# A change to a kernel

A Trainium2 kernel in Tile for eight cores. Each change is traced through the code before it is run; then its result is given, and at the end why.

## The kernel

This version passes the check below.

~~~python
import numpy as np
import ml_dtypes
from concourse import mybir, bass, libnrt
import concourse.tile as tile
dt = mybir.dt
AF = mybir.ActivationFunctionType
ALU = mybir.AluOpType
BF = dt.bfloat16
F32 = dt.float32
AX = mybir.AxisListType
KS = [[0, 1, 2, 18, 19, 0], [3, 4, 5, 15, 16, 17], [6, 7, 8, 12, 13, 14], [8, 9, 10, 10, 11, 12]]
HOME = {}
for _b in range(4):
    for _s in range(6):
        HOME.setdefault(KS[_b][_s], (_b, _s))
WCOLS = list(range(0, 34)) + list(range(94, 128))
NW = 68
NX = 192
def _xc(slot):
    return 32 * slot - (10 if slot > 2 else 0)
def input_shard_spec():
    return {"x": (("core_a", "core_b", "hbm"), None, None, None)}
def _to_rank0(arm):
    rank = arm.logical % 8
    phys = libnrt.logical_to_physical_core_id(arm.logical - rank, arm.node_id_4, trn_type="TRN2")
    mask = libnrt.get_dma_mask_from_physical(arm.pa.phys, phys)
    pa = libnrt.PhysicalAddress.from_phys(phys)
    return rank, phys, mask, pa.rid, pa.pnc
def _reflect(d):
    P = np.zeros((128, 128))
    for a in range(128):
        s = a + d
        s = -s if s < 0 else (254 - s if s > 127 else s)
        P[a, s] = 1
    return P
def _blur(n):
    g = np.exp(-0.5 * np.arange(-4, 5, dtype=np.float64) ** 2)
    g /= g.sum()
    B = np.zeros((n, n))
    for a in range(n):
        for t in range(9):
            B[a, min(max(a + t - 4, 0), n - 1)] += g[t]
    return B
def _consts():
    bf = lambda a: np.ascontiguousarray(a).astype(ml_dtypes.bfloat16)
    f32 = lambda a: np.ascontiguousarray(a).astype(np.float32)
    om = 2 * np.pi / 128
    k = np.arange(20)
    h = np.arange(128)
    al = om * np.outer(k, h + 0.5) + np.pi / 4
    be = om * np.outer(k, h + 0.5)
    A = np.stack([np.stack([np.cos(al) @ _reflect(i - 1), np.sin(al) @ _reflect(i - 1)]) for i in range(3)])
    A = A.transpose(1, 2, 0, 3).reshape(120, 128).T.reshape(64, 2 * 120)
    c1 = np.concatenate([np.concatenate([A, A], 0), np.zeros((128, 16))], 1)
    k2s = np.array(list(range(20)) + [0])
    Bm = np.stack([np.stack([(np.cos(be) @ _reflect(j - 1))[k2s], -(np.sin(be) @ _reflect(j - 1))[k2s]]) for j in range(3)])
    c2 = Bm.transpose(3, 1, 0, 2).reshape(128, 126)
    rep = np.zeros((128, 96))
    rep[0:32] = np.tile(np.eye(32), (1, 3))
    eye3 = np.zeros((128, 32))
    eye3[0:96] = np.tile(np.eye(32), (3, 1))
    blobA = np.concatenate([c2, rep, eye3], 1)
    sc = 2 * np.cos(om * (k[:, None] + k[None]) / 2 + np.pi / 4) * 0.5 / 16384
    cs = np.zeros((4, 32, NX))
    for b in range(4):
        for sl in range(6):
            cs[b, :, _xc(sl) : _xc(sl) + 21] = sc[KS[b][sl]][k2s]
    cs = cs.reshape(128, NX)
    maskg = np.zeros((4, 32, 25))
    for i in range(3):
        for c in range(32):
            maskg[i, c, 3 * (c // 4) + i] = 1
    maskg[1, :, 24] = 1
    blk = np.repeat(np.eye(4), 32, 0)
    blobF = np.concatenate([np.eye(128)[:, 0:72], cs, maskg.reshape(128, 25), blk], 1)
    Bt = _blur(32).T
    Bc = np.zeros((3, 32, 8, 3, 4))
    for g in range(3):
        Bc[g, :, :, g, :] = Bt.reshape(32, 8, 4)
    Bc = Bc.reshape(96, 96)
    Bb = _blur(8).T
    KB = np.zeros((8, 3, 4, 3, 2, 8, 2))
    for g in range(3):
        for a in range(4):
            KB[:, g, a, g, a // 2, :, a % 2] = Bb
    KB = KB.reshape(96, 96)
    mask = (np.abs(np.fft.fftfreq(128)) <= 0.25) * 1.0
    G = _blur(128)
    k21 = np.arange(21)
    a21 = om * np.outer(k21, h)
    cw = (np.cos(a21) @ G.T) * mask
    sw = (np.sin(a21) @ G.T) * mask
    bw = np.zeros((20, 2, 2, NW))
    bw[:, 0, 0] = cw[:20][:, WCOLS]
    bw[:, 0, 1] = -sw[:20][:, WCOLS]
    bw[:, 1, 0] = -sw[1:21][:, WCOLS]
    bw[:, 1, 1] = -cw[1:21][:, WCOLS]
    bw = bw.reshape(20, 4 * NW)
    ch = np.cos(a21) @ G.T
    sh = np.sin(a21) @ G.T
    E = np.zeros((2, 64, 2, 2, 64))
    for i2 in range(2):
        for q, t in enumerate((ch, sh)):
            E[q, 21 * i2 : 21 * i2 + 21, :, i2, :] = t.reshape(21, 64, 2).transpose(0, 2, 1)
    E = E.reshape(128, 256)
    blobB = np.zeros((128, 256 + 192 + 96 + 4 * NW))
    blobB[:, 0:256] = E
    blobB[0:96, 256:352] = Bc
    blobB[0:96, 352:448] = -Bc
    blobB[0:96, 448:544] = KB
    blobB[0:20, 544:] = bw
    return dict(c1=bf(c1), blobA=bf(blobA), blobF=f32(blobF), blobB=bf(blobB))
def kernel(tc, ins, outs):
    nc = tc.nc
    out = outs[0]
    K = {n: nc.inline_tensor(a, name="cst_" + n) for n, a in _consts().items()}
    def load(pool, name, eng, dtype):
        t = pool.tile(list(K[name].shape), dtype, name="t_" + name)
        eng.dma_start(out=t[:], in_=K[name][:, :])
        return t
    def zero(eng, ap):
        eng.memset(ap.bitcast(F32), 0.0)
    with tc.sbuf_pool(name="sb", bufs=1) as sb, tc.psum_pool(name="ps", bufs=1) as ps, tc.manual_schedule():
        def bank(name):
            return ps.tile([128, 512], F32, name=name, tag="bk", bufs=7)
        xt = sb.tile([128, 16, 2, 128], BF, name="xt")
        xsrc = ins["x"][:, :, :, :].flatten().rearrange("(g p f) -> p g f", p=128, f=256)
        XC = ((0, 4), (4, 4), (8, 4), (12, 2), (14, 2))
        def loadx(q, eng):
            p0, np_ = XC[q]
            eng.dma_start(out=xt[:, p0 : p0 + np_].rearrange("p g r w -> p g (r w)"), in_=xsrc[:, p0 : p0 + np_])
        bnp = sb.tile([72, 4], BF, name="bnp")
        def loadbn(n, nm, eng):
            eng.dma_start(out=bnp[:, n : n + 1], in_=ins["L0_conv_bn_" + nm][:].rearrange("(p f) -> p f", f=1))
        loadx(0, nc.sync)
        c1t = load(sb, "c1", nc.scalar, BF)
        loadbn(3, "var", nc.sync)
        loadx(1, nc.scalar)
        loadx(2, nc.sync)
        cwt = sb.tile([72, 32], BF, name="cwt")
        nc.sync.dma_start(out=cwt[:], in_=ins["L0_conv_conv_w"][:, :])
        loadx(3, nc.sync)
        loadx(4, nc.sync)
        blobF = load(sb, "blobF", nc.sync, F32)
        blobA = load(sb, "blobA", nc.sync, BF)
        loadbn(0, "gamma", nc.gpsimd)
        loadbn(2, "mean", nc.gpsimd)
        loadbn(1, "beta", nc.gpsimd)
        lam = sb.tile([32, 3], BF, name="lam")
        nc.gpsimd.dma_start(out=lam[:, 0:1], in_=ins["L0_conv_lamb_l"][:].rearrange("(p f) -> p f", f=1))
        nc.gpsimd.dma_start(out=lam[:, 2:3], in_=ins["L0_conv_inside_all"][:, :, :].rearrange("c a b -> c (a b)"))
        nc.gpsimd.dma_start(out=lam[:, 1:2], in_=ins["L0_conv_lamb_h"][:].rearrange("(p f) -> p f", f=1))
        c1, c2, rep, eye3 = c1t[:], blobA[:, 0:126], blobA[0:32, 126:222], blobA[0:96, 222:254]
        idn, csc, maskg, blkm = blobF[0:72, 0:72], blobF[:, 72:264], blobF[0:96, 264:289], blobF[:, 289:293]
        W = [sb.tile([128, 32, 3, 20], BF, name=f"W{hf}") for hf in range(2)]
        w1 = ins["L1_conv_w1"][:, :, :, :]
        for hf, runs in enumerate((((0, 0, 3), (1, 0, 3), (2, 0, 3), (3, 0, 3)), ((0, 0, 2), (1, 0, 3), (2, 0, 3), (3, 1, 2)))):
            for b, s0, ns in runs:
                k0 = KS[b][3 * hf + s0]
                nc.sync.dma_start(
                    out=W[hf][32 * b : 32 * b + 32, :, s0 : s0 + ns, :].rearrange("p o s k -> p o (s k)"),
                    in_=w1[:, :, k0 : k0 + ns, :].rearrange("i o s k -> i o (s k)"),
                )
        blobB = load(sb, "blobB", nc.sync, BF)
        E, BcT, KB, bw = blobB[:, 0:256], blobB[0:96, 256:448], blobB[0:96, 448:544], blobB[0:20, 544:]
        ones = sb.tile([128, 128], BF, name="ones")
        nc.vector.memset(ones[:], 1.0)
        zz = sb.tile([128, 512], BF, name="zz")
        zero(nc.vector, zz[:])
        dum = sb.tile([1, 1], F32, name="dum")
        nc.vector.memset(dum[:], 0.0)
        VR = [[sb.tile([128, 8, NW], BF, name=f"VR{h}_{r}") for r in range(1, 8)] for h in range(2)]
        def zero_vr(h):
            for r in range(7):
                zero(nc.vector, VR[h][r][:].rearrange("p u w -> p (u w)"))
        zero_vr(0)
        nc.scalar.activation(dum[:], dum[:], AF.Sqrt)
        bnf = sb.tile([72, 2], F32, name="bnf")
        nc.vector.tensor_scalar(bnf[:, 0:1], bnp[:, 3:4], 1e-5, None, ALU.add)
        nc.scalar.activation(bnf[:, 1:2], bnf[:, 0:1], AF.Sqrt)
        sc = sb.tile([72, 2], F32, name="sc")
        nc.vector.reciprocal(sc[:, 0:1], bnf[:, 1:2])
        prod = sb.tile([96, 3, 25], F32, name="prod")
        nc.gpsimd.memset(prod[:], 0.0)
        pooled = sb.tile([33, 96], F32, name="pooled")
        nc.gpsimd.memset(pooled[32:33, :], 1.0)
        T = [sb.tile([20, 16 * 21 + 24], BF, name=f"T{h}") for h in range(2)]
        for h in range(2):
            nc.gpsimd.memset(T[h][:, 0 : 16 * 21 + 1 : 21], 0.0)
            nc.gpsimd.memset(T[h][:, 16 * 21 + 1 :], 0.0)
        NY = 8
        ya = [sb.tile([128, nr, 128], BF, name=f"ya{n}") for n, nr in enumerate((4, 6, 6, 4, 6, 6))]
        ysb = [sb.tile([128, 16, 128], BF, name=f"y{c}") for c in range(NY)]
        def zero_y(y):
            nc.gpsimd.memset(y[:].bitcast(F32)[:, :, 17:47], 0.0)
        for y in ya[0:2]:
            zero_y(y)
        warmup = ps.tile([128, 512], F32, name="warmup", tag="wu", bufs=1)
        def warm(n, w=512):
            for _ in range(n):
                nc.tensor.matmul(warmup[:, 0:w], ones[:], zz[:, 0:w], start=True, stop=True)
        Uf = sb.tile([128, 3840 + 32], BF, name="U")
        zero(nc.vector, Uf[:, 3840:3872])
        U = Uf[:, 0:3840].rearrange("p (c k i m) -> p c k i m", c=2, k=20, i=3)
        warm(5)
        def rows(q, e0, e1):
            p0, np_ = XC[q]
            pu = [bank(f"pu{q}_{i2}") for i2 in range(2)]
            for a in range(np_):
                for r in range(2):
                    for i2 in range(2):
                        sl = slice(64 * i2, 64 * i2 + 64)
                        nc.tensor.matmul(pu[i2][:, 120 * a : 120 * a + 120], xt[sl, p0 + a, r, :], c1[sl, 120 * r : 120 * r + 120], start=r == 0, stop=r == 1)
            for i2, eng in enumerate((e0, e1)):
                m0 = 2 * p0 + i2
                dst = U.rearrange("p c k i m -> p (c k i) m")[:, :, m0 : m0 + 2 * np_ - 1 : 2].rearrange("p f a -> p a f")
                src = pu[i2][:, 0 : 120 * np_].rearrange("p (a f) -> p a f", a=np_)
                if eng is nc.scalar:
                    nc.scalar.copy(dst, src)
                else:
                    eng.tensor_copy(dst, src)
        cw2 = sb.tile([72, 33], F32, name="cw2")
        rows(0, nc.vector, nc.scalar)
        rows(1, nc.vector, nc.scalar)
        nc.gpsimd.tensor_tensor(sc[:, 0:1], sc[:, 0:1], bnp[:, 0:1], ALU.mult)
        nc.gpsimd.tensor_tensor(sc[:, 1:2], sc[:, 0:1], bnp[:, 2:3], ALU.mult)
        nc.gpsimd.tensor_scalar(cw2[:, 0:32], cwt[:], sc[:, 0:1], None, ALU.mult)
        nc.gpsimd.tensor_tensor(cw2[:, 32:33], bnp[:, 1:2], sc[:, 1:2], ALU.subtract)
        rows(2, nc.vector, nc.scalar)
        rows(3, nc.vector, nc.scalar)
        rows(4, nc.scalar, nc.scalar)
        nc.scalar.activation(dum[:], bnf[0:1, 1:2], AF.Tanh)
        cscm = sb.tile([128, NX, 4], F32, name="cscm")
        nc.gpsimd.tensor_tensor(
            cscm[:],
            csc.rearrange("p (x o) -> p x o", o=1).broadcast_to([128, NX, 4]),
            blkm.rearrange("p (o b) -> p o b", o=1).broadcast_to([128, NX, 4]),
            ALU.mult,
        )
        ptb = bank("ptb")
        nc.tensor.transpose(ptb[0:33, 0:72], cw2[:], idn)
        nc.tensor.matmul(ptb[0:96, 72:75], rep, lam[:], start=True, stop=True)
        cwT = sb.tile([33, 72], F32, name="cwT")
        nc.vector.tensor_copy(cwT[:], ptb[0:33, 0:72])
        pv = sb.tile([96, 3], F32, name="pv")
        nc.vector.tensor_copy(pv[:], ptb[0:96, 72:75])
        pm = bank("pm")
        nc.tensor.matmul(pm[0:32, 0:96], U[:, 0, 0, 1, :], ones[:, 0:96], start=True, stop=True)
        c0 = float(np.float32(np.cos(np.pi / 4)).astype(ml_dtypes.bfloat16))
        nc.vector.tensor_scalar(pooled[0:32, :], pm[0:32, 0:96], 1.0 / (16384.0 * c0), None, ALU.mult)
        Zs = sb.tile([96, 20, 3, 21], BF, name="Zs")
        def columns(n):
            Z = bank(f"Z{n}")
            for u in range(5):
                for c in range(2):
                    nc.tensor.matmul(
                        Z[:, 63 * u : 63 * u + 63],
                        Uf[:, 96 * (20 * c + (10 + 5 * n + u) % 20) : 96 * (20 * c + (10 + 5 * n + u) % 20) + 128],
                        c2[:, 63 * c : 63 * c + 63],
                        start=c == 0,
                        stop=c == 1,
                    )
            dst = Zs[:, 5 * n : 5 * n + 5].rearrange("p s j k -> p (s j k)")
            if n == 0:
                nc.vector.tensor_copy(dst, Z[0:96, 0:315])
            else:
                nc.scalar.copy(dst, Z[0:96, 0:315])
        al = sb.tile([96, 3], F32, name="al")
        nc.vector.scalar_tensor_tensor(al[:, 0:1], pv[:, 2:3], 1.0, pv[:, 0:1], ALU.add, ALU.mult)
        ma = sb.tile([96, 24], F32, name="ma")
        nc.vector.tensor_scalar(ma[:], maskg[:, 0:24], al[:, 0:1], None, ALU.mult)
        nc.gpsimd.tensor_scalar(prod[:, 1, 24:25], pv[:, 1:2], 1.0, maskg[:, 24:25], ALU.add, ALU.mult)
        nc.gpsimd.tensor_tensor(al[:, 1:2], pv[:, 2:3], pv[:, 0:1], ALU.mult)
        nc.gpsimd.tensor_scalar(al[:, 2:3], al[:, 1:2], -1.0, maskg[:, 24:25], ALU.mult, ALU.mult)
        Dc = sb.tile([96, 32], BF, name="Dc")
        nc.gpsimd.tensor_scalar(Dc[:], eye3, al[:, 2:3], None, ALU.mult)
        columns(0)
        pf = bank("pf")
        nc.tensor.matmul(pf[0:96, 0:72], pooled[:], cwT[:], start=True, stop=True)
        th = sb.tile([96, 72], F32, name="th")
        nc.scalar.activation(th[:], pf[0:96, 0:72], AF.Tanh)
        columns(1)
        nc.vector.tensor_tensor(
            prod[:, :, 0:24],
            th[:].rearrange("p (x j) -> p j x", j=3),
            ma[:].rearrange("p (o x) -> p o x", o=1).broadcast_to([96, 3, 24]),
            ALU.mult,
        )
        f = sb.tile([96, 3], F32, name="f")
        nc.vector.tensor_reduce(f[:], prod[:], AX.X, ALU.add)
        columns(2)
        D = sb.tile([96, 3, 32], BF, name="D")
        nc.vector.tensor_tensor(
            D[:],
            f[:].rearrange("p (j o) -> p j o", o=1).broadcast_to([96, 3, 32]),
            eye3.rearrange("p (o m) -> p o m", o=1).broadcast_to([96, 3, 32]),
            ALU.mult,
        )
        columns(3)
        warm(2)
        nc.gpsimd.tensor_copy(W[1][0:32, :, 2, :], W[0][0:32, :, 0, :])
        nc.gpsimd.tensor_copy(W[1][96:128, :, 0, :], W[0][96:128, :, 2, :])
        WC = [sb.tile([128, 3, n, 32], BF, name=f"WC{j}") for j, n in enumerate((11, 9))]
        for wc, m0, n in ((WC[0], 0, 11), (WC[1], 11, 9)):
            nc.scalar.copy(wc[:], W[0][:, :, :, m0 : m0 + n].rearrange("p o s k -> p s k o"))
        for y in ya[2:] + ysb[0:6]:
            zero_y(y)
        X = bank("X")
        for runs in (
            ((0, 10, 3), (0, 13, 3), (0, 16, 3), (0, 18, 2)),
            ((3, 8, 3), (3, 5, 3), (3, 2, 3), (2, 0, 1)),
            (None, None, None, (3, 0, 3)),
        ):
            for j in range(3):
                for b, run in enumerate(runs):
                    if run is None:
                        continue
                    s0, z0, ns = run
                    x0 = _xc(s0)
                    o = X[32 * b : 32 * b + 32, x0 : x0 + 32 * ns].rearrange("p (s k) -> p s k", s=ns)[:, :, 0:21]
                    nc.tensor.matmul(o, D[:, j], Zs[:, z0 : z0 + ns, j], start=j == 0, stop=j == 2)
                    if b == 0 and j == 1:
                        nc.tensor.matmul(o[:, 10 - z0, 0:21:20], Dc[:], Zs[:, 10, 1, 0:21:20], start=False, stop=False)
        warm(1)
        S = [sb.tile([128, 6, n, 4], BF, name=f"S{n}") for n in (11, 10)]
        def scale(dst, x0, ns, n):
            xs = X[:, x0 : x0 + 32 * ns].rearrange("p (s k o) -> p s k o", s=ns, o=1)[:, :, 0:n]
            cs = cscm[:, x0 : x0 + 32 * ns, :].rearrange("p (s k) b -> p s k b", s=ns)[:, :, 0:n]
            nc.vector.tensor_tensor(dst, xs.broadcast_to([128, ns, n, 4]), cs, ALU.mult)
        scale(S[0][:], 0, 6, 11)
        scale(S[1][:, 0:3], 11, 3, 10)
        scale(S[1][:, 3:6], 86, 3, 10)
        P = [bank(f"P{hf}") for hf in range(2)]
        Pv = [P[hf][0:96, 0:168].rearrange("p (l s b) -> p l s b", l=21, s=2) for hf in range(2)]
        AB = sb.tile([96, 2, 42, 4], BF, name="AB")
        n = 0
        for part, hf in ((0, 0), (1, 0), (0, 1), (1, 1)):
            w = 11 - part
            for u in range(w):
                m = u + ((11, 0)[hf] if part else (0, 10)[hf])
                for cg in range(3):
                    s = 5 - cg if hf else cg
                    i0 = w * s + u
                    rhs = S[part][:, s, u, :]
                    rhs = bass.AP(rhs.tensor, rhs.offset, [list(rhs.ap[0]), [4 * (6 * w - 1 - 2 * i0), 2], [1, 4]])
                    if hf:
                        wt = W[1][:, :, s - 3, m % 20]
                    elif m % 20 < 11:
                        wt = WC[0][:, s, m % 20, :]
                    else:
                        wt = WC[1][:, s, m - 11, :]
                    nc.tensor.matmul(Pv[hf][32 * cg : 32 * cg + 32, m], wt, rhs, start=True, stop=True)
                n += 1
                if n in (2, 5, 8, 14, 26, 32):
                    nc.tensor.matmul(warmup[96:128, :], ones[:, 0:32], zz[:], start=True, stop=True)
            if part:
                dst = AB[:, :, 21 * hf : 21 * hf + 21].rearrange("p s l b -> p l s b")
                if hf == 0:
                    nc.scalar.copy(dst, Pv[hf])
                else:
                    nc.vector.tensor_copy(dst, Pv[hf])
        zero_vr(1)
        pb = bank("pb")
        pbv = pb[0:96, 0:168].rearrange("p (l b) -> p l b", b=4)
        nc.tensor.matmul(pbv, BcT[:, 0:96], AB[:, 1], start=True, stop=False)
        nc.tensor.matmul(pbv, BcT[:, 0:96], AB[:, 1, ::-1, :], start=False, stop=False)
        nc.tensor.matmul(pbv, BcT[:, 0:96], AB[:, 0], start=False, stop=False)
        nc.tensor.matmul(pbv, BcT[:, 96:192], AB[:, 0, ::-1, :], start=False, stop=True)
        G0 = sb.tile([96, 168], BF, name="G0")
        nc.scalar.copy(G0[:], pb[0:96, 0:168])
        warm(4)
        G1 = sb.tile([96, 168], BF, name="G1")
        with tc.collective(replica_groups=[list(range(8))], shared_outs=[G1[:]], sems=1) as cc:
            (recv,) = cc.sems
            cc.remote_dma_broadcast_einops(G1[:], G0[:], remote_sem=recv, rearrange="R (S a) c -> S (R a) c")
            cc.wait_inc(recv, 16, acquire=[G1[:]])
        for y in ysb[6:]:
            zero_y(y)
        pTs = []
        for hh in range(2):
            pT = bank(f"pT{hh}")
            for kk in range(10):
                b, s = HOME[10 * hh + kk]
                cg, hf = (s, 0) if s < 3 else (5 - s, 1)
                o = 84 * hf + b
                nc.tensor.matmul(pT[0:20, 32 * kk : 32 * kk + 32], G1[:, o : o + 77 : 4], KB[:, 32 * cg : 32 * cg + 32], start=True, stop=True)
            pTs.append(pT)
        warm(2)
        for h in range(2):
            for hh in range(2):
                d = T[h][:, 0:336].rearrange("p (n k) -> p n k", k=21)[:, :, 1 + 10 * hh : 11 + 10 * hh]
                src = pTs[hh][0:20, 0:320].rearrange("p (k n) -> p n k", k=10)[:, 16 * h : 16 * h + 16]
                if hh == 0:
                    nc.vector.tensor_copy(d, src)
                else:
                    nc.scalar.copy(d, src)
        vpieces = ((0, 2, "v"), (2, 3, "s"), (5, 3, "s"), (8, 2, "s"), (10, 3, "s"), (13, 3, "v"))
        V = [sb.tile([128, un, NW], BF, name=f"V{u0}") for u0, un, _ in vpieces]
        def half(n):
            u0, un, eng = vpieces[n]
            pV = bank(f"pV{u0}")
            for u in range(un):
                for sh in range(2):
                    for q in range(2):
                        a = 42 * ((u0 + u) % 8) + 1 - sh
                        nc.tensor.matmul(pV[64 * q : 64 * q + 64, NW * u : NW * u + NW], T[u0 // 8][:, a : a + 64], bw[:, (2 * sh + q) * NW : (2 * sh + q + 1) * NW], start=sh == 0, stop=sh == 1)
            src = pV[:, 0 : NW * un]
            dst = V[n][:].rearrange("p u w -> p (u w)")
            if eng == "v":
                nc.vector.tensor_copy(dst, src)
            else:
                nc.scalar.copy(dst, src)
        oflat = out[:, :, :, :].flatten().rearrange("(b g p f) -> p b g f", b=8, p=128, f=256)
        def image_rows(v, y, row, eng):
            un = v.shape[1]
            py = bank("py")
            pyv = py[:, 0 : 2 * un * NW].rearrange("p (u r w) -> p u r w", u=un, r=2)
            for r in range(2):
                nc.tensor.matmul(pyv[:, :, r], E[:, 128 * r : 128 * r + 128], v, start=True, stop=True)
            yr = y[:, row : row + 2 * un, :]
            yr = bass.AP(yr.tensor, yr.offset, [list(yr.ap[0]), [128, 2 * un], [94, 2], [1, 34]])
            src = pyv.rearrange("p u r (c w) -> p (u r) c w", c=2)
            if eng == "v":
                nc.vector.tensor_copy(yr, src)
            else:
                nc.scalar.copy(yr, src)
        def store(y, lo, hi, g):
            nc.sync.dma_start(out=oflat[:, lo:hi, g, :], in_=y[:].rearrange("p (b r) w -> p b (r w)", r=2))
        for n in range(4):
            half(n)
        image_rows(V[0][:], ya[0], 0, "v")
        store(ya[0], 0, 2, 0)
        image_rows(V[1][:], ya[1], 0, "s")
        store(ya[1], 2, 5, 0)
        image_rows(V[2][:], ya[2], 0, "v")
        store(ya[2], 5, 8, 0)
        half(4)
        half(5)
        image_rows(V[3][:], ya[3], 0, "s")
        store(ya[3], 0, 2, 1)
        image_rows(V[4][:], ya[4], 0, "v")
        store(ya[4], 2, 5, 1)
        image_rows(V[5][:], ya[5], 0, "s")
        store(ya[5], 5, 8, 1)
        with tc.collective(replica_groups=[list(range(8))], shared_outs=[VR[h][r][:] for h in range(2) for r in range(7)], sems=14) as cc:
            for arm in tc.SwitchCoreId([mybir.EngineType.Pool], n=256):
                rank, phys, mask, rid, pnc = _to_rank0(arm)
                if rank == 0:
                    cc.wait_entry_barrier(synchronizes=[])
                    for h in range(2):
                        for r in range(7):
                            cc.wait_inc(cc.sems[7 * h + r], 12 if r < 3 else 6, acquire=[VR[h][r][:]])
                    continue
                eng = [e for e in range(16) if mask >> e & 1]
                for h in range(2):
                    moves = [(V[n], u0 - 8 * h, q) for n, (u0, un, _) in enumerate(vpieces) if u0 // 8 == h for q in range(2)]
                    ne = len(eng) // len(moves)
                    cc.remote_dma_fused([
                        bass.RemoteDMATransfer(
                            dma_engine_mask=sum(1 << e for e in eng[ne * n : ne * n + ne]),
                            srcs=[v[64 * q : 64 * q + 42].rearrange("p u w -> p (u w)")],
                            dsts=[
                                bass.Dst(
                                    VR[h][rank - 1][64 * q : 64 * q + 42, u0 : u0 + v.shape[1]].rearrange("p u w -> p (u w)"),
                                    rid=rid,
                                    pnc=pnc,
                                    write_sem=cc.sems[7 * h + rank - 1].sem,
                                )
                            ],
                            alu_op=bass.HOSTGEN_ALU_COPY,
                        )
                        for n, (v, u0, q) in enumerate(moves)
                    ])
        for arm in tc.SwitchCoreId([mybir.EngineType.PE, mybir.EngineType.DVE, mybir.EngineType.Activation, mybir.EngineType.SP], n=128):
            if arm.logical % 8:
                continue
            n = 0
            pieces = ((0, 3), (3, 3), (6, 2))
            for j in range(14):
                h, r = j // 7, j % 7
                y = ysb[j % NY]
                for u0, un in pieces:
                    image_rows(VR[h][r][:, u0 : u0 + un, :], y, 2 * u0, "vs"[n % 2])
                    n += 1
                store(y, 0, 8, 2 * (r + 1) + h)
~~~

## The check

Each version is built for the chip and then run in the instruction-level simulator with its race detector on. The run must end, and the outputs must be finite and agree with the reference within bounds. A version can fail by a data race, a semaphore race, a deadlock, NaN or inf, wrong values, a read of memory that it has not written, or a refusal by the build. The simulator fills memory that was never written with NaN and refuses most reads of bytes that still belong to an earlier tile. Tile gives a tile its slot at its first write; tiles of one tag take their slots in the order in which the code first writes them, while other ready work may be reordered; a deadlock over slots is found when the kernel is built.

## Change 1, to the kernel above

~~~diff
--- before.py
+++ after.py
@@ -8,7 +8,7 @@
 BF = dt.bfloat16
 F32 = dt.float32
 AX = mybir.AxisListType
-KS = [[0, 1, 2, 18, 19, 0], [3, 4, 5, 15, 16, 17], [6, 7, 8, 12, 13, 14], [8, 9, 10, 10, 11, 12]]
+KS = [[0, 1, 2, 18, 19, 0], [3, 4, 5, 15, 16, 17], [6, 7, 8, 12, 13, 14], [9, 10, 11, 9, 10, 11]]
 HOME = {}
 for _b in range(4):
     for _s in range(6):
@@ -154,13 +154,16 @@
         idn, csc, maskg, blkm = blobF[0:72, 0:72], blobF[:, 72:264], blobF[0:96, 264:289], blobF[:, 289:293]
         W = [sb.tile([128, 32, 3, 20], BF, name=f"W{hf}") for hf in range(2)]
         w1 = ins["L1_conv_w1"][:, :, :, :]
-        for hf, runs in enumerate((((0, 0, 3), (1, 0, 3), (2, 0, 3), (3, 0, 3)), ((0, 0, 2), (1, 0, 3), (2, 0, 3), (3, 1, 2)))):
-            for b, s0, ns in runs:
-                k0 = KS[b][3 * hf + s0]
-                nc.sync.dma_start(
-                    out=W[hf][32 * b : 32 * b + 32, :, s0 : s0 + ns, :].rearrange("p o s k -> p o (s k)"),
-                    in_=w1[:, :, k0 : k0 + ns, :].rearrange("i o s k -> i o (s k)"),
-                )
+        nc.sync.dma_start(
+            out=W[0][:].rearrange("p o s k -> p o (s k)"),
+            in_=bass.AP(w1.tensor, w1.offset, [[60, 4], [12800, 32], [400, 32], [1, 60]]),
+        )
+        for b, ns in ((0, 2), (1, 3), (2, 3)):
+            k0 = KS[b][3]
+            nc.sync.dma_start(
+                out=W[1][32 * b : 32 * b + 32, :, 0:ns, :].rearrange("p o s k -> p o (s k)"),
+                in_=w1[:, :, k0 : k0 + ns, :].rearrange("i o s k -> i o (s k)"),
+            )
         blobB = load(sb, "blobB", nc.sync, BF)
         E, BcT, KB, bw = blobB[:, 0:256], blobB[0:96, 256:448], blobB[0:96, 448:544], blobB[0:20, 544:]
         ones = sb.tile([128, 128], BF, name="ones")
@@ -228,7 +231,7 @@
         nc.gpsimd.tensor_tensor(cw2[:, 32:33], bnp[:, 1:2], sc[:, 1:2], ALU.subtract)
         rows(2, nc.vector, nc.scalar)
         rows(3, nc.vector, nc.scalar)
-        rows(4, nc.scalar, nc.scalar)
+        rows(4, nc.vector, nc.scalar)
         nc.scalar.activation(dum[:], bnf[0:1, 1:2], AF.Tanh)
         cscm = sb.tile([128, NX, 4], F32, name="cscm")
         nc.gpsimd.tensor_tensor(
@@ -249,17 +252,22 @@
         c0 = float(np.float32(np.cos(np.pi / 4)).astype(ml_dtypes.bfloat16))
         nc.vector.tensor_scalar(pooled[0:32, :], pm[0:32, 0:96], 1.0 / (16384.0 * c0), None, ALU.mult)
         Zs = sb.tile([96, 20, 3, 21], BF, name="Zs")
-        def columns(n):
-            Z = bank(f"Z{n}")
+        Zb = {}
+        def columns(n, out=True):
+            Z = Zb[n] = bank(f"Z{n}")
             for u in range(5):
                 for c in range(2):
                     nc.tensor.matmul(
                         Z[:, 63 * u : 63 * u + 63],
-                        Uf[:, 96 * (20 * c + (10 + 5 * n + u) % 20) : 96 * (20 * c + (10 + 5 * n + u) % 20) + 128],
+                        Uf[:, 96 * (20 * c + (9 + 5 * n + u) % 20) : 96 * (20 * c + (9 + 5 * n + u) % 20) + 128],
                         c2[:, 63 * c : 63 * c + 63],
                         start=c == 0,
                         stop=c == 1,
                     )
+            if out:
+                evac(n)
+        def evac(n):
+            Z = Zb[n]
             dst = Zs[:, 5 * n : 5 * n + 5].rearrange("p s j k -> p (s j k)")
             if n == 0:
                 nc.vector.tensor_copy(dst, Z[0:96, 0:315])
@@ -275,11 +283,12 @@
         Dc = sb.tile([96, 32], BF, name="Dc")
         nc.gpsimd.tensor_scalar(Dc[:], eye3, al[:, 2:3], None, ALU.mult)
         columns(0)
+        columns(1, False)
         pf = bank("pf")
         nc.tensor.matmul(pf[0:96, 0:72], pooled[:], cwT[:], start=True, stop=True)
         th = sb.tile([96, 72], F32, name="th")
         nc.scalar.activation(th[:], pf[0:96, 0:72], AF.Tanh)
-        columns(1)
+        evac(1)
         nc.vector.tensor_tensor(
             prod[:, :, 0:24],
             th[:].rearrange("p (x j) -> p j x", j=3),
@@ -299,28 +308,20 @@
         columns(3)
         warm(2)
         nc.gpsimd.tensor_copy(W[1][0:32, :, 2, :], W[0][0:32, :, 0, :])
-        nc.gpsimd.tensor_copy(W[1][96:128, :, 0, :], W[0][96:128, :, 2, :])
-        WC = [sb.tile([128, 3, n, 32], BF, name=f"WC{j}") for j, n in enumerate((11, 9))]
-        for wc, m0, n in ((WC[0], 0, 11), (WC[1], 11, 9)):
-            nc.scalar.copy(wc[:], W[0][:, :, :, m0 : m0 + n].rearrange("p o s k -> p s k o"))
+        nc.gpsimd.tensor_copy(W[1][96:128, :, 0, :], W[0][96:128, :, 0, :])
+        WC = [sb.tile([128, 3, n, 32], BF, name=f"WC{j}") for j, n in enumerate((11, 10))]
+        nc.scalar.copy(WC[0][:], W[0][:, :, :, 0:11].rearrange("p o s k -> p s k o"))
+        nc.scalar.copy(WC[1][:], W[1][:, :, :, 0:10].rearrange("p o s k -> p s k o"))
         for y in ya[2:] + ysb[0:6]:
             zero_y(y)
         X = bank("X")
-        for runs in (
-            ((0, 10, 3), (0, 13, 3), (0, 16, 3), (0, 18, 2)),
-            ((3, 8, 3), (3, 5, 3), (3, 2, 3), (2, 0, 1)),
-            (None, None, None, (3, 0, 3)),
-        ):
+        for s0, zs in ((0, (11, 14, 17, 0)), (3, (9, 6, 3, 0))):
             for j in range(3):
-                for b, run in enumerate(runs):
-                    if run is None:
-                        continue
-                    s0, z0, ns = run
-                    x0 = _xc(s0)
-                    o = X[32 * b : 32 * b + 32, x0 : x0 + 32 * ns].rearrange("p (s k) -> p s k", s=ns)[:, :, 0:21]
-                    nc.tensor.matmul(o, D[:, j], Zs[:, z0 : z0 + ns, j], start=j == 0, stop=j == 2)
+                for b, z0 in enumerate(zs):
+                    o = X[32 * b : 32 * b + 32, _xc(s0) : _xc(s0) + 96].rearrange("p (s k) -> p s k", s=3)[:, :, 0:21]
+                    nc.tensor.matmul(o, D[:, j], Zs[:, z0 : z0 + 3, j], start=j == 0, stop=j == 2)
                     if b == 0 and j == 1:
-                        nc.tensor.matmul(o[:, 10 - z0, 0:21:20], Dc[:], Zs[:, 10, 1, 0:21:20], start=False, stop=False)
+                        nc.tensor.matmul(o[:, 11 - z0, 0:21:20], Dc[:], Zs[:, 11, 1, 0:21:20], start=False, stop=False)
         warm(1)
         S = [sb.tile([128, 6, n, 4], BF, name=f"S{n}") for n in (11, 10)]
         def scale(dst, x0, ns, n):
@@ -330,35 +331,35 @@
         scale(S[0][:], 0, 6, 11)
         scale(S[1][:, 0:3], 11, 3, 10)
         scale(S[1][:, 3:6], 86, 3, 10)
-        P = [bank(f"P{hf}") for hf in range(2)]
-        Pv = [P[hf][0:96, 0:168].rearrange("p (l s b) -> p l s b", l=21, s=2) for hf in range(2)]
+        nc.vector.tensor_copy(W[1][96:128, :, 1:3, :], W[0][96:128, :, 1:3, :])
         AB = sb.tile([96, 2, 42, 4], BF, name="AB")
         n = 0
         for part, hf in ((0, 0), (1, 0), (0, 1), (1, 1)):
             w = 11 - part
+            m0 = (11, 0)[hf] if part else (0, 10)[hf]
+            Pv = bank(f"P{part}{hf}")[0:96, 0 : 8 * w].rearrange("p (l s b) -> p l s b", l=w, s=2)
             for u in range(w):
-                m = u + ((11, 0)[hf] if part else (0, 10)[hf])
+                m = m0 + u
                 for cg in range(3):
                     s = 5 - cg if hf else cg
                     i0 = w * s + u
                     rhs = S[part][:, s, u, :]
                     rhs = bass.AP(rhs.tensor, rhs.offset, [list(rhs.ap[0]), [4 * (6 * w - 1 - 2 * i0), 2], [1, 4]])
-                    if hf:
-                        wt = W[1][:, :, s - 3, m % 20]
-                    elif m % 20 < 11:
-                        wt = WC[0][:, s, m % 20, :]
+                    if hf == part:
+                        wt = WC[hf][:, s - 3 * hf, m, :]
                     else:
-                        wt = WC[1][:, s, m - 11, :]
-                    nc.tensor.matmul(Pv[hf][32 * cg : 32 * cg + 32, m], wt, rhs, start=True, stop=True)
+                        wt = W[hf][:, :, s - 3 * hf, m % 20]
+                    nc.tensor.matmul(Pv[32 * cg : 32 * cg + 32, u], wt, rhs, start=True, stop=True)
                 n += 1
                 if n in (2, 5, 8, 14, 26, 32):
                     nc.tensor.matmul(warmup[96:128, :], ones[:, 0:32], zz[:], start=True, stop=True)
-            if part:
-                dst = AB[:, :, 21 * hf : 21 * hf + 21].rearrange("p s l b -> p l s b")
-                if hf == 0:
-                    nc.scalar.copy(dst, Pv[hf])
-                else:
-                    nc.vector.tensor_copy(dst, Pv[hf])
+            dst = AB[:, :, 21 * hf + m0 : 21 * hf + m0 + w].rearrange("p s l b -> p l s b")
+            if hf:
+                nc.vector.tensor_copy(dst, Pv)
+            elif part:
+                nc.scalar.copy(dst, Pv)
+            else:
+                nc.vector.tensor_copy(dst, Pv)
         zero_vr(1)
         pb = bank("pb")
         pbv = pb[0:96, 0:168].rearrange("p (l b) -> p l b", b=4)
@@ -385,7 +386,8 @@
                 o = 84 * hf + b
                 nc.tensor.matmul(pT[0:20, 32 * kk : 32 * kk + 32], G1[:, o : o + 77 : 4], KB[:, 32 * cg : 32 * cg + 32], start=True, stop=True)
             pTs.append(pT)
-        warm(2)
+        warm(1)
+        warm(1, 256)
         for h in range(2):
             for hh in range(2):
                 d = T[h][:, 0:336].rearrange("p (n k) -> p n k", k=21)[:, :, 1 + 10 * hh : 11 + 10 * hh]
@@ -426,14 +428,16 @@
                 nc.scalar.copy(yr, src)
         def store(y, lo, hi, g):
             nc.sync.dma_start(out=oflat[:, lo:hi, g, :], in_=y[:].rearrange("p (b r) w -> p b (r w)", r=2))
-        for n in range(4):
+        for n in range(3):
             half(n)
+        warm(1, 256)
         image_rows(V[0][:], ya[0], 0, "v")
         store(ya[0], 0, 2, 0)
         image_rows(V[1][:], ya[1], 0, "s")
         store(ya[1], 2, 5, 0)
         image_rows(V[2][:], ya[2], 0, "v")
         store(ya[2], 5, 8, 0)
+        half(3)
         half(4)
         half(5)
         image_rows(V[3][:], ya[3], 0, "s")
~~~

### Trace

1. Hunks in order, as inventory.
 - `KS[3]` becomes `[9, 10, 11, 9, 10, 11]`, which feeds `HOME` and `cs`.
 - The W loads become one DMA for all of `W[0]` and three DMAs into `W[1]`, blocks 0 to 2.
 - `rows(4, ...)` moves one evacuation to VectorE.
 - `columns` rotates its start from 10 to 9, and `evac` is split out (tag "bk", banks Z0 to Z3). `pf` is now written after Z1.
 - The copies into `W[1][96:128]` change, and `WC[1]` is now [128,3,10,32] taken from `W[1]`.
 - X is formed by two runs of 3 slots, and the Dc index is 11.
 - A VectorE copy into `W[1][96:128, :, 1:3, :]` is added after the `scale` calls.
 - P is split into four banks, with four evacuations into AB.
 - `warm` counts change, and `half(3)` is issued later.

2. Does every k keep a home? Block 0 gives 0,1,2,18,19. Block 1 gives 3,4,5,15,16,17. Block 2 gives 6,7,8,12,13,14. Block 3 gives 9,10,11 at slots 0 to 2. That is all 20. The mirror access pairs slot s with 5-s: in block 3, 9 pairs with 11, 10 with 10, and 11 with 9, each summing to 20. The pairing is sound.

3. Does X match the rotation? Zs index i now holds k = (9+i)%20. For s0=0, starts 11,14,17,0 give k = 0,3,6,9. For s0=3, starts 9,6,3,0 give 18,15,12,9. The run from 9 covers 18,19,0, with index 11 being k=0. Dc goes to `o[:, 11 - z0]`: position 0 for z0=11 and position 2 for z0=9. Both are the k=0 slots. The largest slice is 17:20, inside 20.

4. Is the `W[0]` source right? Steps 60, 12800, 400, 1 mean k0 = 3b, input channel, output channel, and 60 contiguous elements for a [32,32,20,20] tensor. The starts 0,3,6,9 equal `KS[b][0]`. Both sides hold 128*32*60 = 245,760 elements in the same order. The two sides are split differently (4 × 32 against 128). The Trainium skill's DMA page takes the slowest dim of each side separately, and 4 and 128 give k = 4 engines: slow, but a complete transfer. The w1 shape itself is not printed; the old slices are consistent with it.

5. Banks of tag "bk", counting first writes from 0: pu 0 to 9, ptb 10, pm 11, Z0 12, Z1 13, pf 14, Z2 15, Z3 16, X 17, P00 18, P10 19, P01 20, P11 21, pb 22, pT0 23, pT1 24. With 7 slots, pf needs a slot released by an earlier entry, such as entry 7 (pu3_1), evacuated in `rows(3)`. pT1 needs one too, such as that of X, read by the last `scale`. No holder waits for the tile that needs its slot. On ScalarE, Tanh precedes `evac(1)`, and on PE the pf matmul follows Z1 without needing its evacuation, so no cycle forms.

6. P split. Part 0 has w=11 and part 1 has w=10, so 88 and 80 fp32 columns, inside one 2 KiB bank. For (0,0), m = 0..10; for (1,0), m = 11..20; for (0,1), m = 10..20; for (1,1), m = 0..9. The AB slices are 0:11, 11:21, 31:42 and 21:31, which cover 42 entries once. `WC[0]` is used with m up to 10 (size 11) and `WC[1]` with m up to 9 (size 10). Indices stay in range.

7. Who writes all of `W[1]` before its first full read? The DMAs write block 0 slots 0:2, block 1 slots 0:3 and block 2 slots 0:3. GpSimd writes `W[1][0:32, :, 2, :]` and `W[1][96:128, :, 0, :]`. Partitions 96:128, slots 1 and 2, remain. Their only writer is `nc.vector.tensor_copy(W[1][96:128, :, 1:3, :], W[0][96:128, :, 1:3, :])`, standing after `scale(S[1][:, 3:6], 86, 3, 10)`.

8. Is there a reader before that line? `nc.scalar.copy(WC[1][:], W[1][:, :, :, 0:10].rearrange("p o s k -> p s k o"))` stands before `X = bank("X")`. It reads all 128 partitions and all three slots, k 0:10. In code order this read comes first, so the dependency recorded towards the later VectorE copy is write-after-read: it makes that copy wait for the ScalarE read and cannot feed it. The old code loaded slots 1:3 of block 3 by `(3, 1, 2)`; that run is gone.

9. Size of the hole: 32 partitions * 32 outputs * 2 slots * 10 values, never written by any earlier instruction. The pool has `bufs=1` and W1 has its own name, so nothing fills it on W1's behalf. Does anything correct `WC[1]` later? No other line writes it.

10. Does the hole matter downstream? For part 1, hf 1, `wt = WC[hf][:, s - 3 * hf, m, :]` uses slots 2, 1, 0 over all 128 contraction rows. Slots 2 and 1 hold the fill in rows 96:128. The zero entries of S for other blocks do not cancel NaN, so P11, AB and G0 would be polluted. The part 0, hf 1 matmuls read W[1] directly, after the VectorE copy, and are sound.

11. Remaining places. `half(3)` still precedes `image_rows(V[3][:], ...)` and the sending of V. `evac(1)` precedes the X matmuls. `zero_vr(1)` is unchanged. No further fault appears there.

12. Weighing: the scalar copy into `WC[1]` meets unwritten SBUF on every schedule, well before any output. NaN in later tiles is its consequence, so the read itself should be the first failure. The forecast is a read of never-written memory at the `WC[1]` copy.

Verdict before the run: it reads memory that it has not written, or goes out of bounds (chance of passing: 3 in 100).

### Result

The version read memory that it had not written, or went out of bounds.

~~~text
concourse.bass_interp.WorkerFailure: Worker process crashed during simulation: 1 (exit code 1), 2 (exit code 1), 3 (exit code 1), 4 (exit code 1), 5 (exit code 1), 6 (exit code 1), 7 (exit code 1), 8 (exit code 1)
Worker 1 raised RuntimeError: Attempt to read data for sbuf tensor W1_126 (id: 14) accessed memory that's partially uninitialized
(The other workers' errors are in this exception's `raised`, and on stderr.)
~~~

## Trying a fix

Step 8 found it, with step 9's size: W1_126 in the message is the tile W[1], read by the ScalarE copy into WC[1]. Its hole, partitions 96:128 slots 1:3, needs its writer before that read. Moving the existing VectorE copy ahead supplies this and keeps the shortened loads.

~~~diff
--- before.py
+++ after.py
@@ -310,4 +310,5 @@
         nc.gpsimd.tensor_copy(W[1][0:32, :, 2, :], W[0][0:32, :, 0, :])
         nc.gpsimd.tensor_copy(W[1][96:128, :, 0, :], W[0][96:128, :, 0, :])
+        nc.vector.tensor_copy(W[1][96:128, :, 1:3, :], W[0][96:128, :, 1:3, :])
         WC = [sb.tile([128, 3, n, 32], BF, name=f"WC{j}") for j, n in enumerate((11, 10))]
         nc.scalar.copy(WC[0][:], W[0][:, :, :, 0:11].rearrange("p o s k -> p s k o"))
@@ -332,5 +333,4 @@
         scale(S[1][:, 0:3], 11, 3, 10)
         scale(S[1][:, 3:6], 86, 3, 10)
-        nc.vector.tensor_copy(W[1][96:128, :, 1:3, :], W[0][96:128, :, 1:3, :])
         AB = sb.tile([96, 2, 42, 4], BF, name="AB")
         n = 0
~~~

All three slots of all four blocks of W[1] now have writers before the copy into WC[1], so its dependency becomes a read after a write. The moved copy needs only the W[0] load, hence no cycle, and no tile or bank is added. The remaining risk is a fault that the early stop hid, in the W[0] access pattern, the rotated slots or the four P banks; the recounts of those come out even. Chance of passing: 90 in 100.

The patched version passed the check.

The run confirms that `W[1]` is written before it is read and that the whole change passes with the line in its new place; it was not run on a chip. The patch cures the fault. It gives up the late place of the VectorE copy: the `scale` calls now stand behind it on VectorE, so that copy, and its wait for the `W[0]` load, come before them. The source pattern of `W[0]` and the four P banks were not tested alone.

## Why change 1 failed

The rule comes from the check's text: memory that was never written holds NaN, and a version can fail by reading it. A writer that stands later in the code is ordered after the read and cannot feed it. Before the change, the run `(3, 1, 2)` loaded slots 1 and 2 of block 3 by DMA, and no line copied from `W[1]` into `WC[1]`.

A chip would be harmed (not run): `WC[1]` would take whatever bytes SBUF held in the unwritten part of `W[1]`, and for part 1, hf 1, slots 1 and 2 the block 3 rows multiply nonzero entries of S, giving wrong sums.

The trace in hindsight. The forecast before the first run was right. Steps 7 and 8 decided it, by listing the writers of `W[1]` and placing the full read before the last of them. Recounted: 32 partitions * 32 outputs * 2 slots * 10 values unwritten; `W[0]` 128*32*60 = 245,760; bank entries pu 0 to 9 through pT1 24; AB slices 11 + 10 + 11 + 10 = 42. Step 4 rested on an unprinted w1 shape. The patched version keeps that DMA and passes, so its bounds doubt is settled for the simulator. The slot order of step 5 and the rotation of step 3 also stand in the patched version.

To carry over. When the loads or copies that fill a tile change, or a new read of the tile is added, list the writers of each region that the read covers and check that every such region has a writer before the read in code order, since a later writer is ordered after the read rather than feeding it.
